# A change to a kernel

A Trainium2 kernel in Tile. Each change is traced through the code before it is run; then its result is given, and at the end why.

## The inputs

From the reference program:

~~~python
kernel_name = 'mk_xattn_ffn_d1_seqx_r4_ed9e60'
~~~

The reference program's inputs, by name, type and shape:

~~~text
x: float32 [2, 1024, 256]
ctx_1024: float32 [2, 154, 256]
L0_xattn_Wq: float32 [16, 256, 16]
L0_xattn_bq: float32 [16, 16]
L0_xattn_Wk: float32 [16, 256, 16]
L0_xattn_bk: float32 [16, 16]
L0_xattn_Wv: float32 [16, 256, 16]
L0_xattn_bv: float32 [16, 16]
L0_xattn_Wo: float32 [256, 256]
L0_xattn_bo: float32 [256]
L0_ffn_router_w: float32 [8, 256]
L0_ffn_w1: float32 [8, 1024, 256]
L0_ffn_w2: float32 [8, 256, 1024]
~~~

## The kernel

This version passes the check below. Lines that stand in the diff are not repeated here, as marked.

~~~python
from contextlib import ExitStack
import concourse.bass as bass
import concourse.tile as tile
from concourse import mybir
from concourse._compat import with_exitstack
from concourse.masks import make_identity
F32 = mybir.dt.float32
AF = mybir.ActivationFunctionType
ALU = mybir.AluOpType
AX = mybir.AxisListType
PSUM = bass.MemoryType.PSUM
P = 128
B, S, D = 2, 1024, 256
H, DK = 16, 16
SC = 154
KC = SC // 2
E, FF, TOPK = 8, 1024, 2
EPS = 1e-5
NT = B * S // P
TB = 4
NB = NT // TB
DC = D // P
HC = FF // P
HPC = P // DK
NR = B * S
# ... lines 26 to 31 stand in the diff
QG = H // QJ
QR = P // QJ
SM = P
SX = SC - P
@with_exitstack
def kernel_body(
    ctx: ExitStack,
    tc: tile.TileContext,
    x: bass.AP,
    cx: bass.AP,
    wq: bass.AP,
    wk: bass.AP,
    wv: bass.AP,
    wo: bass.AP,
    bq: bass.AP,
    bk: bass.AP,
    bv: bass.AP,
    bo: bass.AP,
    rw: bass.AP,
    w1: bass.AP,
    w2: bass.AP,
    out: bass.AP,
):
    nc = tc.nc
    const = ctx.enter_context(tc.tile_pool(name="const", bufs=1))
# ... lines 57 to 69 stand in the diff
    nc.sync.dma_start(out=cx_sb, in_=rows[0:SM])
    nc.sync.dma_start(out=cxr_sb, in_=rows[SM:SC])
    x_sb = []
    for n in range(NB):
        t = const.tile([P, TB, D], F32, name=f"x_sb{n}")
        x_sb.append(t)
    def load_x(n):
        rows = x[n * TB * P : (n + 1) * TB * P, :]
        nc.sync.dma_start(out=x_sb[n], in_=rows.rearrange("(i p) d -> p i d", p=P))
    def load(ap, shape, name):
        t = const.tile(shape, F32, name=name)
        nc.sync.dma_start(out=t, in_=ap)
        return t
    wk_sb = temp([P, DC, D], "wk_sb")
    nc.sync.dma_start(out=wk_sb, in_=wk)
    load_x(0)
    bkp = const.tile([P, QG], F32, name="bkp")
    bqp = const.tile([P, QG], F32, name="bqp")
    nc.vector.memset(bkp, 0.0)
    nc.vector.memset(bqp, 0.0)
    for src, dst in ((bk, bkp), (bq, bqp)):
        for j in range(QJ):
            for half in range(QG // DC):
                r = (half * QJ + j) * DK
                nc.sync.dma_start(
                    out=dst[j * QR : j * QR + DK, half : QG : QG // DC], in_=src[r : r + DK, :]
                )
    wv_sb = work.tile([P, DC, D], F32, tag="er", name="wv_sb", bufs=1)
    nc.sync.dma_start(out=wv_sb, in_=wv)
    wq_sb = temp([P, DC, D], "wq_sb")
    nc.sync.dma_start(out=wq_sb, in_=wq)
    bv_sb = load(bv.partition_broadcast(P), [P, D], "bv_sb")
    for n in range(1, NB):
        load_x(n)
    wop = const.tile([P, DC, D], F32, name="wop")
    for j in range(QJ):
        for gg in range(2):
            r = (gg * QJ + j) * DK
            nc.sync.dma_start(
                out=wop[j * QR + gg * DK : j * QR + (gg + 1) * DK, :, :], in_=wo[r : r + DK, :, :]
            )
    bo_sb = load(bo.partition_broadcast(P), [P, D], "bo_sb")
    rw_sb = load(rw, [P, DC, E], "rw_sb")
    ident = const.tile([P, P], F32, name="ident")
    make_identity(nc, ident)
    below = const.tile([P, P], F32, name="below")
    nc.gpsimd.memset(below, 1.0)
    nc.gpsimd.affine_select(
        out=below, in_=below, compare_op=ALU.is_gt, fill=0.0, base=0,
        pattern=[[1, P]], channel_multiplier=-1,
    )
    ones = const.tile([P, P], F32, name="ones")
    nc.gpsimd.memset(ones, 1.0)
    tok = const.tile([P, NT], I32, name="tok")
    nc.gpsimd.iota(tok, pattern=[[P, NT]], base=0, channel_multiplier=1)
    first = const.tile([P, E], F32, name="first")
    nc.gpsimd.iota(
        first, pattern=[[NR, E]], base=0, channel_multiplier=0,
        allow_small_or_imprecise_dtypes=True,
    )
    before = const.tile([P, E, E], F32, name="before")
    nc.gpsimd.memset(before, 1.0)
    nc.gpsimd.affine_select(
        out=before, in_=before, compare_op=ALU.is_gt, fill=0.0, base=0,
        pattern=[[1, E], [-1, E]], channel_multiplier=0,
    )
    upto = const.tile([P, E, E], F32, name="upto")
    nc.gpsimd.memset(upto, 1.0)
    nc.gpsimd.affine_select(
# ... lines 139 to 149 stand in the diff
        allow_small_or_imprecise_dtypes=True,
    )
    eps_sb = const.tile([P, 1], F32, name="eps_sb")
    nc.gpsimd.memset(eps_sb, EPS)
# ... lines 154 to 160 stand in the diff
    w2_sb = const.tile([P, E, HC * D], F32, name="w2_sb")
    def load_w2(e):
        nc.sync.dma_start(out=w2_sb[:, e, :], in_=w2[e].rearrange("p h d -> p (h d)"))
    def moments(mv, i, src):
        st = work.tile([P, nc.vector.BN_STATS_DIM], F32, tag="st", name="st", bufs=4)
        nc.vector.bn_stats(out=st, in_=src)
        nc.vector.bn_aggr(out=mv[:, i, :], in_=st)
    def inverse_deviation(mv, n, name):
        sd = work.tile([P, n], F32, tag=f"sd{name}", name=f"sd{name}")
        nc.scalar.activation(sd, mv[:, :, 1], AF.Sqrt, bias=eps_sb)
        r = work.tile([P, n], F32, tag=f"rs{name}", name=f"rs{name}")
        nc.vector.reciprocal(r, sd)
        return r
    def normalized(eng, src, mv, r, i):
        xn = work.tile([P, D], F32, tag="xn", name="xn", bufs=4)
        eng.tensor_scalar(
            xn, src, mv[:, i, 0:1], r[:, i : i + 1], ALU.subtract, ALU.mult
        )
        return xn
    mv1 = const.tile([P, NT, 2], F32, name="mv1")
    def first_norm(n):
        for i in range(TB):
# ... lines 183 to 189 stand in the diff
            eng.tensor_copy(
                dst[:, dc, :, :, 0:DK],
                src[:, dc, :].rearrange("p (g j k) -> p g j k", g=QG, j=QJ),
            )
    mark = const.tile([P, 1], F32, name="mark")
# ... lines 195 to 201 stand in the diff
            cols = slice(dc * P, (dc + 1) * P)
            nc.tensor.transpose(tp[:, b, 0:SM], cx_sb[:, b, cols], ident)
            nc.tensor.transpose(tp[:, b, SM:SC], cxr_sb[:, b, cols], ident[:SX, :SX])
        nc.vector.tensor_copy(cxT[:, dc], tp)
    kaug = const.tile([P, B, QG, SC], F32, name="kaug")
    for g in range(QG):
        kp = ps_one([P, B, SC], f"kp{g}")
        for dc in range(DC):
            nc.tensor.matmul(
                kp, wkp[:, dc, g].rearrange("p j k -> p (j k)"), cxT[:, dc],
                start=dc == 0, stop=dc == DC - 1,
            )
        nc.scalar.activation(kaug[:, :, g, :], kp, AF.Identity, bias=bkp[:, g : g + 1])
    krem = const.tile([P, B, QG, QJ, QR], F32, name="krem")
    nc.gpsimd.memset(krem, 0.0)
    for j in range(QJ):
        r = slice(j * QR, (j + 1) * QR)
        for b in range(B):
            nc.gpsimd.tensor_copy(krem[r, b, :, j, 0:SX], kaug[r, b, :, SM:SC])
    vaug = const.tile([P, B, QG, QJ, QR], F32, name="vaug")
# ... lines 222 to 228 stand in the diff
            nc.vector.tensor_copy(
                cxrT[:, dc, b, :, 0:SX],
                cxT[:, dc, b, SM:SC].unsqueeze(1).to_broadcast([P, QJ, SX]),
            )
    bv_v = bv_sb.rearrange("p (g j k) -> p g j k", g=QG, j=QJ)
    for b in range(B):
        vp = ps_one([P, D], f"vp{b}")
        for dc in range(DC):
            nc.tensor.matmul(
                vp, cxT[:, dc, b, 0:SM], wv_sb[:, dc, :], start=dc == 0, stop=dc == DC - 1
            )
        nc.vector.tensor_tensor(
            vaug[:, b, :, :, 0:DK], vp.rearrange("p (g j k) -> p g j k", g=QG, j=QJ), bv_v,
            ALU.add,
        )
        vr = ps_one([P, D], f"vr{b}")
        for dc in range(DC):
            nc.tensor.matmul(
                vr, cxrT[:, dc, b].rearrange("p j k -> p (j k)"), wv_sb[:, dc, :],
                start=dc == 0, stop=dc == DC - 1,
            )
        vr_v = vr.rearrange("p (g j k) -> p g j k", g=QG, j=QJ)
        for j in range(QJ):
            r = slice(j * QR, j * QR + SX)
            nc.vector.tensor_tensor(
                vrem[r, b, :, j, 0:DK], vr_v[r, :, j, :], bv_v[r, :, j, :], ALU.add
            )
            nc.vector.memset(vrem[r, b, :, j, DK:QR], 1.0)
    rs1 = [first_norm(n) for n in range(NB)]
    state: dict = {}
    def transposed(srcs, dst, name):
        for dc in range(DC):
            tp = ps_one([P, len(srcs) * P], f"{name}{dc}")
            for i, src in enumerate(srcs):
                nc.tensor.transpose(
                    tp[:, i * P : (i + 1) * P], src[:, dc * P : (dc + 1) * P], ident
                )
            if dc % 2:
                nc.scalar.copy(dst[:, dc, :], tp)
            else:
                nc.vector.tensor_copy(dst[:, dc, :], tp)
    def prep_norm(n):
        state["xn", n] = [
            normalized(nc.gpsimd, x_sb[n][:, i, :], mv1[:, n * TB : (n + 1) * TB, :], rs1[n], i)
            for i in range(TB)
        ]
    def prep_transpose(n):
        xnT = work.tile([P, DC, TB * P], F32, tag="xT", name=f"xnT{n}", bufs=1)
        transposed(state.pop(("xn", n)), xnT, f"xt{n}_")
        state["xnT", n] = xnT
    negmax = const.tile([P, TB, QG, QJ, QR], F32, name="negmax")
# ... lines 280 to 286 stand in the diff
            nc.tensor.matmul(
                qp, wqp[:, dc, g].rearrange("p j k -> p (j k)"), xnT[:, dc, :],
                start=dc == 0, stop=dc == DC - 1,
            )
# ... lines 291 to 313 stand in the diff
        for i in range(TB):
            nc.tensor.transpose(
                tp[:, i * P : (i + 1) * P],
# ... lines 317 to 334 stand in the diff
        for gg in range(2):
            g = half * 2 + gg
            nc.tensor.matmul(
                st[:, gg, :], krem[:, b, g].rearrange("p j k -> p (j k)"), q[:, g, :],
                start=True, stop=True,
            )
        et = work.tile([P, 2, TB * P], F32, tag="er", name=f"er{n}_{half}", bufs=1)
        nc.scalar.activation(et, st, AF.Exp)
        state["er", n, half] = et
# ... lines 344 to 350 stand in the diff
        av = ps_one([P, TB * P], f"av{n}_{g}")
        nc.tensor.matmul(
            av, vrem[:, b, g].rearrange("p j k -> p (j k)"), state["er", n, half][:, gg, :],
            start=True, stop=False,
        )
        for j in range(QJ):
            nc.tensor.matmul(
                av[j * QR : (j + 1) * QR, :], vaug[:, b, g, j, :],
                state["et", n, g, j // 2][:, j % 2, :], start=False, stop=True,
            )
        nc.vector.transpose(u[:, gg, :], av)
        if gg:
            uv = u.rearrange("p g (b r) -> p b g r", r=QR)
            rd = work.tile([P, TB * P // QR, 2], F32, tag="rd", name=f"rd{n}_{half}")
            nc.vector.reciprocal(rd, uv[:, :, :, DK])
            w = work.tile([P, TB * P], F32, tag="w", name=f"w{n}_{half}", bufs=1)
            shape = [P, TB * P // QR, 2, DK]
            nc.vector.tensor_tensor(
                w.rearrange("p (b g k) -> p b g k", g=2, k=DK), uv[:, :, :, 0:DK],
                rd.unsqueeze(3).to_broadcast(shape), ALU.mult,
            )
            nc.vector.transpose(state["catT", n][:, half, :], w)
    mv2 = const.tile([P, NT, 2], F32, name="mv2")
    def add_bias(n):
        nc.gpsimd.tensor_tensor(
            x_sb[n], x_sb[n], bo_sb.unsqueeze(1).to_broadcast([P, TB, D]), ALU.add
        )
    def project(n, half):
        catT = state["catT", n]
        op = ps_one([P, 2, D], f"op{n}_{half}")
        for ii in range(2):
            i = half * 2 + ii
            for c in range(DC):
                nc.tensor.matmul(
                    op[:, ii, :], catT[:, c, i * P : (i + 1) * P], wop[:, c, :],
                    start=c == 0, stop=c == DC - 1,
                )
        two = slice(half * 2, half * 2 + 2)
        nc.vector.tensor_tensor(x_sb[n][:, two, :], op, x_sb[n][:, two, :], ALU.add)
        for i in (half * 2, half * 2 + 1):
            t = n * TB + i
            acc = x_sb[n][:, i, :]
            nc.sync.dma_start(out=out[t * P : (t + 1) * P, :], in_=acc)
            moments(mv2, t, acc)
            state["acc", t] = acc
    def second_norm(n):
        mv = mv2[:, n * TB : (n + 1) * TB, :]
        r = inverse_deviation(mv, TB, "b")
        state["x2n", n] = [
            normalized(nc.vector, state.pop(("acc", n * TB + i)), mv, r, i) for i in range(TB)
        ]
    def second_transpose(n):
        x2n = state.pop(("x2n", n))
        for i in range(TB):
            t = n * TB + i
            nc.sync.dma_start(out=x2n_d[t * P : (t + 1) * P, :], in_=x2n[i])
        x2T = work.tile([P, DC, TB * P], F32, tag="xT", name=f"x2T{n}", bufs=1)
        transposed(x2n, x2T, f"x2t{n}_")
# ... lines 409 to 415 stand in the diff
            for dc in range(DC):
                nc.tensor.matmul(
                    lp[:, i, :], x2T[:, dc, i * P : (i + 1) * P], rw_sb[:, dc, :],
                    start=dc == 0, stop=dc == DC - 1,
                )
        shape = [P, TB, E]
        full = [P, TB, E, E]
        def small(s, name, dt=F32):
            return work.tile(s, dt, tag=name, name=f"{name}{n}", bufs=1)
        mx = small([P, TB], "mx")
        nc.vector.tensor_reduce(out=mx, in_=lp, axis=AX.X, op=ALU.max)
        pr = small(shape, "pr")
        nc.vector.tensor_tensor(pr, lp, mx.unsqueeze(2).to_broadcast(shape), ALU.subtract)
        nc.scalar.activation(pr, pr, AF.Exp)
        sm = small([P, TB], "sm")
        nc.vector.tensor_reduce(out=sm, in_=pr, axis=AX.X, op=ALU.add)
        nc.vector.reciprocal(sm, sm)
# ... lines 433 to 441 stand in the diff
        rank = small(shape, "rank")
        nc.vector.tensor_reduce(out=rank, in_=gt, axis=AX.X, op=ALU.add)
        took = small(shape, "took")
        nc.vector.tensor_scalar(took, rank, float(TOPK), None, ALU.is_lt)
        base = small(shape, "base")
# ... lines 447 to 452 stand in the diff
        row = small(shape, "row")
        nc.vector.tensor_tensor(row, pp, first.unsqueeze(1).to_broadcast(shape), ALU.add)
        rows = small([P, TB, TOPK], "rows")
        entry = work.tile([P, TB, TOPK, 2], F32, tag="entry", name=f"entry{n}")
        for k in range(TOPK):
            one = small(shape, f"one{k}")
            nc.vector.tensor_scalar(one, rank, float(k), None, ALU.is_equal)
            pick = small(shape, f"pick{k}")
            nc.vector.tensor_tensor(pick, one, row, ALU.mult)
            nc.vector.tensor_reduce(out=rows[:, :, k], in_=pick, axis=AX.X, op=ALU.add)
            nc.vector.tensor_tensor(pick, one, pr, ALU.mult)
            nc.vector.tensor_reduce(out=entry[:, :, k, 1], in_=pick, axis=AX.X, op=ALU.add)
            nc.vector.tensor_copy(
                entry.bitcast(I32)[:, :, k, 0], tok[:, n * TB : (n + 1) * TB]
            )
        rows_i = work.tile([P, TB, TOPK], I32, tag="rows_i", name=f"rows_i{n}")
        nc.vector.tensor_copy(rows_i, rows)
        for i in range(TB):
            for k in range(TOPK):
                ins = nc.gpsimd.indirect_dma_start(
                    out=tab_d,
                    out_offset=bass.IndirectOffsetOnAxis(ap=rows_i[:, i, k : k + 1], axis=0),
                    in_=entry[:, i, k, :],
                    in_offset=None,
# ... lines 477 to 649 stand in the diff
    def heads(w):
        return _rows(np, w.transpose(1, 0, 2).reshape(D, H * DK))
    return {
        "x": x.reshape(B * S, D),
        "cx": ctx_1024.reshape(B * SC, D),
        "wq": heads(Wq),
        "wk": heads(Wk),
        "wv": heads(Wv),
        "wo": _rows(np, Wo),
        "bq": bq.reshape(DC, P).T,
        "bk": bk.reshape(DC, P).T,
        "bv": bv.reshape(1, D),
        "bo": bo.reshape(1, D),
        "rw": _rows(np, router_w.T),
        "w1": w1.reshape(E, FF, DC, P).transpose(0, 3, 2, 1),
        "w2": w2.reshape(E, D, HC, P).transpose(0, 3, 2, 1),
    }
_INS = [
    "x", "ctx_1024", "L0_xattn_Wq", "L0_xattn_bq", "L0_xattn_Wk", "L0_xattn_bk",
    "L0_xattn_Wv", "L0_xattn_bv", "L0_xattn_Wo", "L0_xattn_bo", "L0_ffn_router_w",
    "L0_ffn_w1", "L0_ffn_w2",
]
_ORDER = ["x", "cx", "wq", "wk", "wv", "wo", "bq", "bk", "bv", "bo", "rw", "w1", "w2"]
def kernel(**inputs):
    import numpy as _np
    import concourse.bacc as _bacc
    import concourse.tile as _tile
    from concourse import mybir as _mybir
    from concourse.bass_utils import run_bass_kernel_spmd as _run
    nc = _bacc.Bacc("TRN2", target_bir_lowering=False, num_devices=1)
    laid = _laid_out(_np, *[_np.asarray(inputs[name]) for name in _INS])
    arrays, args = {}, []
    for name in _ORDER:
        a = _np.ascontiguousarray(laid[name])
        arrays[f"in_{name}_dram"] = a
        args.append(nc.dram_tensor(f"in_{name}_dram", a.shape, _mybir.dt.from_np(a.dtype), kind="ExternalInput").ap())
    args.append(nc.dram_tensor("out_0_dram", (B * S, D), _mybir.dt.float32, kind="ExternalOutput").ap())
    with _tile.TileContext(nc) as tc:
        kernel_body(tc, *args)
    r = _run(nc, [arrays], core_ids=[0])
    return r.results[0]["out_0_dram"].reshape(B, S, D)
~~~

## The check

Each version is built for the chip and then run in the instruction-level simulator with its race detector on. The run must end, and the outputs must be finite and agree with the reference within bounds. A version can fail by a data race, a semaphore race, a deadlock, NaN or inf, wrong values, a read of memory that it has not written, or a refusal by the build. The simulator fills memory that was never written with NaN and refuses most reads of bytes that still belong to an earlier tile. Tile gives a tile its slot at its first write; tiles of one tag take their slots in the order in which the code first writes them, while other ready work may be reordered; a deadlock over slots is found when the kernel is built. The race detector takes semaphore waits and drains, with what follows from them, as order. Queue order serves between TensorE's matmuls and transposes, except in the row-tile case below; on another engine it does not order a compute instruction's write after an earlier compute instruction's read, whatever the distance. It also counts as data races, when nothing orders them, two engines on one PSUM bank and 32-partition quadrant, reads included; two matmuls from different row tiles of one tiling mode into one bank and quadrant; and two Pool instructions in which different Q7 cores both read or both write the same 16 partitions, the cores being counted from each operand's start partition. A wait on an engine's compute instruction covers its earlier compute instructions. Most reads of SBUF or PSUM bytes last written under another tensor's name are refused, padding included.

## Change 1, to the kernel above

~~~diff
--- before.py
+++ after.py
@@ -26,6 +26,7 @@
 RPT = NR // P
 LAST = E * RPT
 NJ = TOPK * NR // P + E - 1
+FULL = {n: TOPK * n * TB - E + 1 for n in (2, 3)}
 NOBODY = 1 << 20
 I32 = mybir.dt.int32
 QJ = 4
@@ -57,13 +58,13 @@
     work = ctx.enter_context(tc.tile_pool(name="work", bufs=2))
     ps = ctx.enter_context(tc.tile_pool(name="ps", bufs=2, space=PSUM))
     def ps_two(name):
-        return ps.tile([P, 2, 512], F32, tag="two", name=name, bufs=3)
+        return ps.tile([P, 2, 512], F32, tag="two", name=name, bufs=2)
     def ps_one(shape, name):
-        return ps.tile(shape, F32, tag="one", name=name, bufs=2)
+        return ps.tile(shape, F32, tag="one", name=name, bufs=3)
+    def ps_y(shape, name):
+        return ps.tile(shape, F32, tag="y", name=name, bufs=1)
     def temp(shape, name):
-        return work.tile(shape, F32, tag="et", name=name, bufs=5)
-    def big(shape, name):
-        return work.tile(shape, F32, tag="big", name=name, bufs=3)
+        return work.tile(shape, F32, tag="et", name=name, bufs=4)
     cx_sb = temp([P, B, D], "cx_sb")
     cxr_sb = temp([SX, B, D], "cxr_sb")
     rows = cx.rearrange("(b s) d -> s b d", b=B)
@@ -139,11 +140,12 @@
         out=upto, in_=upto, compare_op=ALU.is_ge, fill=0.0, base=0,
         pattern=[[1, E], [-1, E]], channel_multiplier=0,
     )
-    many = const.tile([1, RPT], F32, name="many")
-    nc.gpsimd.iota(
-        many, pattern=[[P, RPT]], base=0, channel_multiplier=0,
-        allow_small_or_imprecise_dtypes=True,
-    )
+    many = const.tile([1, 2, RPT], F32, name="many")
+    for k, base in enumerate((1, P)):
+        nc.gpsimd.iota(
+            many[:, k, :], pattern=[[P, RPT]], base=base, channel_multiplier=0,
+            allow_small_or_imprecise_dtypes=True,
+        )
     jth = const.tile([1, NJ], F32, name="jth")
     nc.gpsimd.iota(
         jth, pattern=[[1, NJ]], base=0, channel_multiplier=0,
@@ -154,7 +156,7 @@
     dram = ctx.enter_context(tc.tile_pool(name="dram", bufs=1, space=bass.MemoryType.DRAM))
     x2n_d = dram.tile([NR, D], F32, name="x2n_d")
     tab_d = dram.tile([(LAST + 1) * P, 2], F32, name="tab_d")
-    nobody = temp([P, LAST + 1, 2], "nobody")
+    nobody = work.tile([P, LAST + 1, 2], F32, tag="hT", name="nobody")
     nc.gpsimd.memset(nobody, 0.0)
     nc.gpsimd.memset(nobody.bitcast(I32)[:, :, 0:1], NOBODY)
     nc.sync.dma_start(out=tab_d.rearrange("(p a) c -> p a c", p=P), in_=nobody)
@@ -183,7 +185,7 @@
             moments(mv1, n * TB + i, x_sb[n][:, i, :])
         return inverse_deviation(mv1[:, n * TB : (n + 1) * TB, :], TB, f"a{n}")
     wqp = const.tile([P, DC, QG, QJ, QR], F32, name="wqp")
-    wkp = temp([P, DC, QG, QJ, QR], "wkp")
+    wkp = work.tile([P, DC, QG, QJ, QR], F32, tag="hT", name="wkp")
     for eng, src, dst in ((nc.vector, wk_sb, wkp), (nc.gpsimd, wq_sb, wqp)):
         eng.memset(dst, 0.0)
         for dc in range(DC):
@@ -195,7 +197,7 @@
     nc.vector.tensor_reduce(out=mark, in_=ident[:, DK::QR], axis=AX.X, op=ALU.add)
     nc.vector.tensor_scalar(bkp, bkp, mark, None, ALU.add)
     nc.vector.tensor_scalar(bqp, bqp, DK**-0.5, None, ALU.mult)
-    cxT = const.tile([P, DC, B, SC], F32, name="cxT")
+    cxT = work.tile([P, DC, B, SC], F32, tag="u", name="cxT", bufs=1)
     for dc in range(DC):
         tp = ps_one([P, B, SC], f"tpc{dc}")
         for b in range(B):
@@ -222,7 +224,7 @@
     nc.gpsimd.memset(vaug, 1.0)
     vrem = const.tile([P, B, QG, QJ, QR], F32, name="vrem")
     nc.gpsimd.memset(vrem, 0.0)
-    cxrT = const.tile([P, DC, B, QJ, QR], F32, name="cxrT")
+    cxrT = work.tile([P, DC, B, QJ, QR], F32, tag="w", name="cxrT", bufs=1)
     nc.gpsimd.memset(cxrT, 0.0)
     for b in range(B):
         for dc in range(DC):
@@ -280,7 +282,7 @@
     nc.gpsimd.memset(negmax, 0.0)
     def prep_q(n, g):
         if g == 0:
-            state["q", n] = big([P, QG, TB * P], f"q{n}")
+            state["q", n] = work.tile([P, QG, TB * P], F32, tag="q", name=f"q{n}")
         xnT = state["xnT", n]
         qp = ps_one([P, TB * P], f"qp{n}_{g}")
         for dc in range(DC):
@@ -291,23 +293,26 @@
         nc.scalar.activation(
             state["q", n][:, g, :], qp, AF.Identity, bias=bqp[:, g : g + 1], scale=DK**-0.5
         )
-    def maxima(n, i, half, pair):
+    def maxima(n, i, half):
         b, q = n * TB * P // S, state["q", n]
-        sc = ps_two(f"mx{n}_{i}_{half}_{pair}")
-        g0, j0 = half * 2, pair * 2
-        for jj in range(2):
-            r = slice((j0 + jj) * QR, (j0 + jj) * QR + DK)
-            for gg in range(2):
+        g0 = half * 2
+        sc = [ps_two(f"mx{n}_{i}_{half}_{pair}") for pair in range(2)]
+        for gg in range(2):
+            for j in range(QJ):
+                r = slice(j * QR, j * QR + DK)
                 nc.tensor.matmul(
-                    sc[:, jj, gg * SC : (gg + 1) * SC],
+                    sc[j // 2][:, j % 2, gg * SC : (gg + 1) * SC],
                     q[r, g0 + gg, i * P : (i + 1) * P], kaug[r, b, g0 + gg, :],
                     start=True, stop=True,
                 )
-        nc.vector.tensor_reduce(
-            out=negmax[:, i, g0 : g0 + 2, j0 : j0 + 2, DK].rearrange("p g j -> p j g"),
-            in_=sc[:, :, 0 : 2 * SC].rearrange("p j (g s) -> p j g s", g=2),
-            axis=AX.X, op=ALU.max, negate=True,
-        )
+        for pair in range(2):
+            nc.vector.tensor_reduce(
+                out=negmax[:, i, g0 : g0 + 2, pair * 2 : pair * 2 + 2, DK].rearrange(
+                    "p g j -> p j g"
+                ),
+                in_=sc[pair][:, :, 0 : 2 * SC].rearrange("p j (g s) -> p j g s", g=2),
+                axis=AX.X, op=ALU.max, negate=True,
+            )
     def lower(n, g):
         q = state["q", n]
         tp = ps_one([P, TB * P], f"nm{n}_{g}")
@@ -317,18 +322,18 @@
                 negmax[:, i, g].rearrange("p j k -> p (j k)"), ident,
             )
         nc.vector.tensor_tensor(q[:, g, :], q[:, g, :], tp, ALU.add)
-    def exps(n, g, pair):
+    def exps(n, g):
         b, q = n * TB * P // S, state["q", n]
-        st = ps_two(f"st{n}_{g}_{pair}")
-        for jj in range(2):
-            j = pair * 2 + jj
+        st = [ps_two(f"st{n}_{g}_{pair}") for pair in range(2)]
+        for j in range(QJ):
             r = slice(j * QR, j * QR + DK + 1)
             nc.tensor.matmul(
-                st[:, jj, :], kaug[r, b, g, 0:SM], q[r, g, :], start=True, stop=True
-            )
-        et = temp([P, 2, TB * P], f"et{n}_{g}_{pair}")
-        nc.scalar.activation(et, st, AF.Exp)
-        state["et", n, g, pair] = et
+                st[j // 2][:, j % 2, :], kaug[r, b, g, 0:SM], q[r, g, :], start=True, stop=True
+            )
+        for pair in range(2):
+            et = temp([P, 2, TB * P], f"et{n}_{g}_{pair}")
+            nc.scalar.activation(et, st[pair], AF.Exp)
+            state["et", n, g, pair] = et
     def last_exps(n, half):
         b, q = n * TB * P // S, state["q", n]
         st = ps_two(f"sr{n}_{half}")
@@ -344,7 +349,7 @@
     def values(n, g):
         b, half, gg = n * TB * P // S, g // 2, g % 2
         if g == 0:
-            state["catT", n] = work.tile([P, DC, TB * P], F32, tag="catT", name=f"catT{n}")
+            state["catT", n] = work.tile([P, DC, TB * P], F32, tag="catT", name=f"catT{n}", bufs=1)
         if gg == 0:
             state["u", n, half] = work.tile([P, 2, TB * P], F32, tag="u", name=f"u{n}_{half}", bufs=1)
         u = state["u", n, half]
@@ -409,7 +414,7 @@
         state["x2T", n] = x2T
     seen = const.tile([P, E], F32, name="seen")
     nc.gpsimd.memset(seen, 0.0)
-    def route(n):
+    def logits(n):
         x2T = state.pop(("x2T", n))
         lp = ps_one([P, TB, E], f"lp{n}")
         for i in range(TB):
@@ -433,9 +438,9 @@
         nc.vector.tensor_tensor(pr, pr, sm.unsqueeze(2).to_broadcast(shape), ALU.mult)
         pj = pr.unsqueeze(2).to_broadcast(full)
         pe = pr.unsqueeze(3).to_broadcast(full)
-        gt = small(full, "gt")
+        gt = work.tile(full, F32, tag="xn", name=f"gt{n}", bufs=4)
         nc.vector.tensor_tensor(gt, pj, pe, ALU.is_gt)
-        eq = small(full, "eq")
+        eq = work.tile(full, F32, tag="xn", name=f"eq{n}", bufs=4)
         nc.vector.tensor_tensor(eq, pj, pe, ALU.is_equal)
         nc.vector.tensor_tensor(eq, eq, before.unsqueeze(1).to_broadcast(full), ALU.mult)
         nc.vector.tensor_tensor(gt, gt, eq, ALU.add)
@@ -447,6 +452,12 @@
         for i in range(TB):
             nc.vector.tensor_copy(base[:, i, :], seen)
             nc.vector.tensor_tensor(seen, seen, took[:, i, :], ALU.add)
+        state["routed", n] = pr, rank, took, base
+    def place(n):
+        pr, rank, took, base = state.pop(("routed", n))
+        shape = [P, TB, E]
+        def small(s, name, dt=F32):
+            return work.tile(s, dt, tag=name, name=f"{name}{n}", bufs=1)
         pp = ps_one([P, TB, E], f"pp{n}")
         nc.tensor.matmul(pp, below, took, start=True, stop=False)
         nc.tensor.matmul(pp, ones, base, start=False, stop=True)
@@ -477,173 +488,207 @@
                 )
                 tc.declare_no_dep(ins.ins, group="table", reason="distinct rows")
                 tc.add_to_no_dep_group("table", ins.ins)
-    def plan():
-        np_ = ps_one([P, E], "np")
+    done = const.tile([1, E + 1], F32, name="done")
+    nc.gpsimd.memset(done, 0.0)
+    def plan(first_j, count, full):
+        np_ = ps_one([P, E], f"np{first_j}")
         nc.tensor.matmul(np_, ones, seen, start=True, stop=True)
         def small(s, name, dt=F32):
-            return const.tile(s, dt, name=name)
+            return work.tile(s, dt, tag=name, name=f"{name}{first_j}", bufs=1)
         num = small([1, E], "num")
         nc.vector.tensor_copy(num, np_[0:1, :])
         cmp = small([1, E, RPT], "cmp")
         nc.vector.tensor_tensor(
             cmp, num.unsqueeze(2).to_broadcast([1, E, RPT]),
-            many.unsqueeze(1).to_broadcast([1, E, RPT]), ALU.is_gt,
+            many[:, int(full)].unsqueeze(1).to_broadcast([1, E, RPT]), ALU.is_ge,
         )
         til = small([1, E], "til")
         nc.vector.tensor_reduce(out=til, in_=cmp, axis=AX.X, op=ALU.add)
+        nc.vector.tensor_tensor(til, til, done[:, 0:E], ALU.subtract)
         part = small([1, E, E], "part")
         nc.vector.tensor_tensor(
             part, til.unsqueeze(1).to_broadcast([1, E, E]), upto[0:1], ALU.mult
         )
         end = small([1, E], "end")
         nc.vector.tensor_reduce(out=end, in_=part, axis=AX.X, op=ALU.add)
-        over = small([1, NJ, E], "over")
+        over = work.tile([1, NJ, E], F32, tag="over", name=f"over{first_j}", bufs=1)[:, 0:count, :]
         nc.vector.tensor_tensor(
-            over, jth.unsqueeze(2).to_broadcast([1, NJ, E]),
-            end.unsqueeze(1).to_broadcast([1, NJ, E]), ALU.is_ge,
-        )
-        which = small([1, 2, NJ], "which")
+            over, jth[:, 0:count].unsqueeze(2).to_broadcast([1, count, E]),
+            end.unsqueeze(1).to_broadcast([1, count, E]), ALU.is_ge,
+        )
+        which = const.tile([1, 2, count], F32, name=f"which{first_j}")
         nc.vector.tensor_reduce(out=which[:, 0, :], in_=over, axis=AX.X, op=ALU.add)
         nc.vector.tensor_scalar(which[:, 0, :], which[:, 0, :], float(E - 1), None, ALU.min)
-        free = small([1, E], "free")
-        nc.vector.tensor_scalar(free, til, -1.0, float(RPT), ALU.mult, ALU.add)
+        skip = small([1, E], "skip")
+        nc.vector.tensor_scalar(skip, til, -1.0, float(RPT), ALU.mult, ALU.add)
+        nc.vector.tensor_tensor(skip, skip, done[:, 0:E], ALU.subtract)
+        nc.vector.tensor_tensor(skip, skip, done[:, 1 : E + 1], ALU.add)
         nc.vector.tensor_tensor(
-            over, over, free.unsqueeze(1).to_broadcast([1, NJ, E]), ALU.mult
+            over, over, skip.unsqueeze(1).to_broadcast([1, count, E]), ALU.mult
         )
         nc.vector.tensor_reduce(out=which[:, 1, :], in_=over, axis=AX.X, op=ALU.add)
-        nc.vector.tensor_tensor(which[:, 1, :], which[:, 1, :], jth, ALU.add)
+        nc.vector.scalar_tensor_tensor(
+            out=which[:, 1, :], in0=jth[:, 0:count], scalar=done[:, 0:1], in1=which[:, 1, :],
+            op0=ALU.add, op1=ALU.add,
+        )
         nc.vector.tensor_scalar(which[:, 1, :], which[:, 1, :], float(LAST), None, ALU.min)
-        which_i = const.tile([1, 2, NJ], I32, name="which_i")
+        which_i = const.tile([1, 2, count], I32, name=f"which_i{first_j}")
         nc.vector.tensor_copy(which_i, which)
-        state["which"] = which_i
-    def first_stage(n):
-        return [(prep_norm, n), (prep_transpose, n)] + [(prep_q, n, g) for g in range(QG)]
-    def maxima_of(n):
-        return [(maxima, n, i, half, pair) for i in range(TB) for half in range(2) for pair in range(2)]
-    def lower_of(n):
-        return [(lower, n, g) for g in range(QG)]
-    def run(steps):
-        for what, *args in steps:
-            what(*args)
-    def mixed(main, fill):
-        at = 0
-        for k, step in enumerate(main):
-            run([step])
-            to = len(fill) * (k + 1) // len(main)
-            run(fill[at:to])
-            at = to
-    run(first_stage(0) + maxima_of(0) + lower_of(0))
-    for n in range(NB):
-        more = n + 1 < NB
-        mx = maxima_of(n + 1) if more else []
-        before_ = n - 1
-        for g in range(QG):
-            main = [(exps, n, g, 0), (exps, n, g, 1)]
-            if g % 2 == 0:
-                main.append((last_exps, n, g // 2))
-            if g:
-                main.append((values, n, g - 1))
-            elif n:
-                main.append((values, n - 1, QG - 1))
-            fill = []
-            if g == 0:
-                fill = (first_stage(n + 1) if more else []) + [(add_bias, n)]
-            elif g == 1:
-                fill = mx[:7] + ([(project, before_, 0), (project, before_, 1)] if n else [])
-            elif g == 2:
-                fill = mx[7:14] + ([(second_norm, before_), (second_transpose, before_)] if n else [])
-            else:
-                fill = mx[14:] + ([(route, before_)] if n else [])
-            mixed(main, fill + [(load_w2, n * 2 + g // 2)] * (g % 2))
-            if g == QG - 1 and more:
-                run(lower_of(n + 1))
-    run([(values, NB - 1, QG - 1), (project, NB - 1, 0), (project, NB - 1, 1)])
-    run([(second_norm, NB - 1), (second_transpose, NB - 1), (route, NB - 1)])
-    plan()
-    which = state["which"]
+        for k in range(count):
+            state["which", first_j + k] = which_i[:, :, k : k + 1]
+        if full:
+            nc.vector.tensor_tensor(end, end, til, ALU.subtract)
+            nc.vector.tensor_scalar(end, end, -1.0, float(count), ALU.mult, ALU.add)
+            nc.vector.tensor_scalar(end, end, 0.0, None, ALU.max)
+            nc.vector.tensor_tensor(end, end, til, ALU.min)
+            nc.vector.tensor_tensor(done[:, 0:E], done[:, 0:E], end, ALU.add)
     SP, PE = mybir.EngineType.SP, mybir.EngineType.PE
     xg = [const.tile([P, D], F32, name=f"xg{i}") for i in range(3)]
     ag = [const.tile([P, D], F32, name=f"ag{i}") for i in range(3)]
     for t in xg + ag:
         nc.gpsimd.memset(t, 0.0)
+    ents = const.tile([P, NJ, 2], F32, name="ents")
     def chosen(j, row, engine, most):
         return nc.values_load(
-            which[0:1, row, j : j + 1], engines=[engine], min_val=0, max_val=most,
+            state["which", j][0:1, row, :], engines=[engine], min_val=0, max_val=most,
             skip_runtime_bounds_check_because="clamped by plan()",
         )
+    def entries(j):
+        tile_ = chosen(j, 1, SP, LAST)
+        nc.sync.dma_start(out=ents[:, j, :], in_=tab_d[bass.ds(tile_ * P, P), :])
+    def row_of(j):
+        return bass.IndirectOffsetOnAxis(ap=ents.bitcast(I32)[:, j, 0:1], axis=0)
     def fetch(j):
-        tile_ = chosen(j, 1, SP, LAST)
-        ent = work.tile([P, 2], F32, tag="ent", name=f"ent{j}", bufs=6)
-        nc.sync.dma_start(out=ent, in_=tab_d[bass.ds(tile_ * P, P), :])
         e = chosen(j, 0, SP, E - 1)
-        w1t = big([P, DC, FF], f"w1_{j}")
+        w1t = work.tile([P, DC, FF], F32, tag="w1", name=f"w1_{j}")
         nc.sync.dma_start(out=w1t, in_=w1[bass.ds(e, 1)].rearrange("e p c f -> p (e c) f"))
         nc.gpsimd.indirect_dma_start(
-            out=xg[j % 3], out_offset=None, in_=x2n_d,
-            in_offset=bass.IndirectOffsetOnAxis(ap=ent.bitcast(I32)[:, 0:1], axis=0),
+            out=xg[j % 3], out_offset=None, in_=x2n_d, in_offset=row_of(j),
             bounds_check=NR - 1, oob_is_err=False,
         )
-        state["ent", j], state["w1", j] = ent, w1t
+        state["w1", j] = w1t
     def flip_rows(j):
         xgT = work.tile([P, DC, P], F32, tag="xgT", name=f"xgT{j}")
-        tp = ps_two(f"xgt{j}")[:, 0, 0 : DC * P].rearrange("p (c t) -> p c t", c=DC)
+        tp = ps_one([P, DC, P], f"xgt{j}")
         for dc in range(DC):
             nc.tensor.transpose(tp[:, dc, :], xg[j % 3][:, dc * P : (dc + 1) * P], ident)
         nc.vector.tensor_copy(xgT, tp)
         state["xgT", j] = xgT
-    def expand(j):
-        w1t, xgT = state.pop(("w1", j)), state.pop(("xgT", j))
-        hT = temp([P, HC, P], f"hT{j}")
-        hp = ps_two(f"hp{j}").rearrange("p h (q t) -> p (h q) t", t=P)
-        for hc in range(HC):
+    def expand(j, half):
+        if half == 0:
+            state["hT", j] = work.tile([P, HC, P], F32, tag="hT", name=f"hT{j}")
+        w1t, xgT, hT = state["w1", j], state["xgT", j], state["hT", j]
+        hp = ps_one([P, HC // 2, P], f"hp{j}_{half}")
+        for q in range(HC // 2):
+            hc = half * (HC // 2) + q
             for dc in range(DC):
                 nc.tensor.matmul(
-                    hp[:, hc, :], w1t[:, dc, hc * P : (hc + 1) * P], xgT[:, dc, :],
+                    hp[:, q, :], w1t[:, dc, hc * P : (hc + 1) * P], xgT[:, dc, :],
                     start=dc == 0, stop=dc == DC - 1,
                 )
-            if hc % 4 == 3:
-                part = slice(hc - 3, hc + 1)
-                nc.scalar.activation(hT[:, part, :], hp[:, part, :], AF.Gelu)
-        state["hT", j] = hT
+        nc.scalar.activation(hT[:, half * (HC // 2) : (half + 1) * (HC // 2), :], hp, AF.Gelu)
     def gather_sum(j):
-        ent = state["ent", j]
         nc.gpsimd.indirect_dma_start(
-            out=ag[j % 3], out_offset=None, in_=out,
-            in_offset=bass.IndirectOffsetOnAxis(ap=ent.bitcast(I32)[:, 0:1], axis=0),
+            out=ag[j % 3], out_offset=None, in_=out, in_offset=row_of(j),
             bounds_check=NR - 1, oob_is_err=False,
         )
-    def contract(j):
-        hT, ent = state.pop(("hT", j)), state.pop(("ent", j))
-        e = chosen(j, 0, PE, E - 1)
-        yp = ps_one([P, D], f"yp{j}")
+    def contract(j, half):
+        hT = state["hT", j]
+        if half == 0:
+            state["e", j] = chosen(j, 0, PE, E - 1)
+            state["yp", j] = ps_y([P, D], f"yp{j}")
+        e, yp = state["e", j], state["yp", j]
         flat = w2_sb.rearrange("p e f -> p (e f)")
-        for hc in range(HC):
+        for hc in range(half * (HC // 2), (half + 1) * (HC // 2)):
             nc.tensor.matmul(
                 yp, hT[:, hc, :], flat[:, bass.ds(e * (HC * D) + hc * D, D)],
                 start=hc == 0, stop=hc == HC - 1,
             )
+        if half == 0:
+            return
         nc.vector.scalar_tensor_tensor(
-            out=ag[j % 3], in0=yp, scalar=ent[:, 1:2], in1=ag[j % 3],
+            out=ag[j % 3], in0=yp, scalar=ents[:, j, 1:2], in1=ag[j % 3],
             op0=ALU.mult, op1=ALU.add,
         )
         nc.gpsimd.indirect_dma_start(
-            out=out, in_=ag[j % 3], in_offset=None,
-            out_offset=bass.IndirectOffsetOnAxis(ap=ent.bitcast(I32)[:, 0:1], axis=0),
+            out=out, in_=ag[j % 3], in_offset=None, out_offset=row_of(j),
             bounds_check=NR - 1, oob_is_err=False,
         )
-    fetch(0)
-    fetch(1)
-    flip_rows(0)
-    for j in range(NJ):
-        if j + 2 < NJ:
-            fetch(j + 2)
-        if j + 1 < NJ:
-            flip_rows(j + 1)
-        expand(j)
-        if j:
-            contract(j - 1)
-        gather_sum(j)
-    contract(NJ - 1)
+    def run(steps):
+        for what, *args in steps:
+            what(*args)
+    def first_stage(n):
+        return [(prep_norm, n), (prep_transpose, n)] + [(prep_q, n, g) for g in range(QG)]
+    def maxima_of(n):
+        return [(maxima, n, i, half) for i in range(TB) for half in range(2)]
+    def lower_of(n):
+        return [(lower, n, g) for g in range(QG)]
+    def middle(n):
+        p, m = n - 1, n + 1
+        more = m < NB
+        q = first_stage(m) if more else []
+        mx = maxima_of(m) if more else []
+        yield from [(exps, n, 0)] + ([(values, p, QG - 1)] if n else [])
+        yield from [(last_exps, n, 0)]
+        if n:
+            yield from [(project, p, 0), (project, p, 1), (second_norm, p)]
+        yield from q[:2] + [(load_w2, n * 2), (exps, n, 1), (values, n, 0)]
+        yield from ([(second_transpose, p)] if n else []) + q[2:4]
+        yield from ([(logits, p)] if n else []) + q[4:]
+        yield from [(exps, n, 2), (values, n, 1)] + mx[:2]
+        yield from ([(place, p)] if n else [])
+        yield from [(last_exps, n, 1)] + mx[2:4]
+        if p == 1:
+            yield from tiles_from(0, FULL[2])
+        if p == 2:
+            yield from tiles_from(FULL[2], FULL[3] - FULL[2])
+        yield from [(add_bias, n), (load_w2, n * 2 + 1), (exps, n, 3)] + mx[4:6]
+        yield from [(values, n, 2)] + mx[6:]
+        yield from lower_of(m) if more else []
+    def tiles_from(j0, count):
+        return [(plan, j0, count, True)] + [(entries, j) for j in range(j0, j0 + count)]
+    def last():
+        n = NB - 1
+        yield from [(values, n, QG - 1), (project, n, 0), (project, n, 1), (second_norm, n)]
+        yield from [(second_transpose, n), (logits, n), (place, n)]
+    def experts(j0, j1):
+        for j in range(j0, j1):
+            first, final = j == j0, j == j1 - 1
+            if first:
+                yield [(fetch, k) for k in range(j, min(j + 2, j1))] + [(flip_rows, j)]
+            yield ([(fetch, j + 2)] if j + 2 < j1 else []) + [(expand, j, 0)]
+            yield ([] if final else [(flip_rows, j + 1)]) + [(expand, j, 1)]
+            if first:
+                yield [(gather_sum, j)]
+            else:
+                yield [(contract, j - 1, 0)]
+                yield [(contract, j - 1, 1), (gather_sum, j)]
+        yield [(contract, j1 - 1, 0), (contract, j1 - 1, 1)]
+    def both(steps, parts, every):
+        k = 0.0
+        for step in steps:
+            run([step])
+            k += every
+            while k >= 1:
+                k -= 1
+                run(next(parts, []))
+    run(first_stage(0) + maxima_of(0) + lower_of(0))
+    for n in range(2):
+        run(middle(n))
+    parts = experts(0, FULL[3])
+    steps = list(middle(2))
+    known = max(k for k, step in enumerate(steps) if step[0] is entries) + 1
+    run(steps[: known + 4])
+    both(steps[known + 4 :], parts, 1.0)
+    both(middle(3), parts, 0.6)
+    both(last(), parts, 1.5)
+    for part in parts:
+        run(part)
+    plan(FULL[3], NJ - FULL[3], False)
+    for j in range(FULL[3], NJ):
+        entries(j)
+    for part in experts(FULL[3], NJ):
+        run(part)
 def _rows(np, a):
     return a.reshape(-1, P, a.shape[-1]).transpose(1, 0, 2)
 def _laid_out(np, x, ctx_1024, Wq, bq, Wk, bk, Wv, bv, Wo, bo, router_w, w1, w2):
~~~

### Trace

1. The hunks, in order.
- `FULL` = {2: 16-8+1 = 9, 3: 24-8+1 = 17}; `NJ` = 32+7 = 39.
- PSUM tags: `two` 3 to 2 slots, `one` 2 to 3, new `y` 1. SBUF: `et` 5 to 4, `big` replaced by `q` and `w1`.
- `many` gains a second row (bases 1 and 128).
- `nobody` and `wkp` move to tag `hT`; `cxT` to `u`; `cxrT` to `w`; `gt` and `eq` to `xn`; `catT` gets one slot.
- `maxima` and `exps` now write two `two` tiles per call, visiting all four row tiles.
- `route` is split into `logits` and `place`.
- `plan` runs three times with `done`; entries go to `ents`.
- `expand` and `contract` are halved; `flip_rows` and `expand` use tag `one`.
- The step order is rewritten in `middle`, `last`, `experts` and `both`.

2. PSUM space. `two` is 2*512*4 = 4096 B, two banks, so 2*2 + 3 + 1 = 8 banks. `hp` is 4*128*4 = 2048 B, one bank. This fits exactly.

3. Row tiles in one bank. In `maxima`, `sc[j // 2][:, j % 2, ...]` gives j=0,1 the two banks of `sc[0]` and j=2,3 those of `sc[1]`. For gg=1 each j returns to its own bank from the same row tile. The second `start=True` there clears bits but not the finished gg=0 data. `exps` uses the same map. Every row tile has its own bank, as the Trainium skill's PSUM page demands of concurrent row tiles.

4. SBUF space, in bytes per partition with tiles rounded to 32.
- Const: w2 65536, x_sb 16384, negmax 8192, xg/ag 6144, kaug 4928, krem, vaug, vrem and wqp 4096 each, wop 2048, bv and bo 2048, ident, below and ones 1536, `before` and `upto` 512, mv1 and mv2 256, which pairs 704, ents 320, the rest about 656. Total about 125,650.
- Work: et, q and w1 16384 each, hT 8192, er, xT, xn, u and catT 4096 each, w and xgT 2048 each, plan 2144, route small tiles 1248, the rest about 1,220. Total about 86,530.
- Sum about 212,190, against about 208 KiB, about 212,800. About 600 B remain. The Trainium skill calls 208 KiB approximate, so this is thin, but no overflow is shown.

5. Setup tags. `nobody` and `wkp` take the two `hT` slots; the table DMA and the kp matmuls free them well before `hT0`. `cxT` in `u` is freed by the kp, vp and vr matmuls and the copies into `cxrT`, all written before `u0_0`. `et` in setup: cx_sb, cxr_sb, wk_sb, wq_sb are four tiles in four slots. Nothing loops there.

6. `xn`, four slots (`tag="xn", name="xn", bufs=4`). Users are now `prep_norm` (4 tiles), `second_norm` (4 tiles) and `logits` (2 tiles). Question: is each group of four released before the next group is needed?

Before the change, `first_stage(n + 1)` ran whole at g=0, and `second_norm` was followed directly by `second_transpose` at g=2. So each group's consumer came before the next group's first write.

After it, `middle(0)` has n=0: no `second_norm`. `prep_norm(1)` and `prep_transpose(1)` are adjacent in `q[:2]`, so the group is freed.

`middle(1)` has p=0, m=2. The code order is:
- `exps(1,0)`, `values(0,3)`, `last_exps(1,0)`, `project(0,0)`, `project(0,1)`
- `second_norm(0)`: four `xn` tiles, filling all four slots
- `q[:2]` = `prep_norm(2)`: four more `xn` tiles; then `prep_transpose(2)`
- `load_w2`, `exps(1,1)`, `values(1,0)`
- `second_transpose(0)`: the reader of the first four.

7. Can the second group obtain slots? The first write of `prep_norm(2)`'s tile 0 needs one of the four `x2n` tiles to be released. Their readers are all in `second_transpose(0)`: the DMA `nc.sync.dma_start(out=x2n_d[...], in_=x2n[i])` and the transposes into `ps_one` tiles `x2t0_0` and `x2t0_1`.

Could `second_transpose(0)` be scheduled ahead, as ready work? Its DMAs could. Its transposes first-write tiles of PSUM tag `one`. In that tag the code order is `xt2_0`, `xt2_1` (from `prep_transpose(2)`), then `av1_0`, then `x2t0_0`, `x2t0_1`. Tiles of one tag are first written in code order, so `x2t0_0` cannot be written before `xt2_0`.

The first write of `xt2_0` is the transpose of `prep_norm(2)`'s tile 0, which has no slot. The cycle is:
xn(2)[0] waits for release of one of the four x2n(0) tiles; each of them waits for its transpose into `x2t0_0`; that waits for the first write of `xt2_0`; that waits for xn(2)[0].

The third `one` buffer does not help, since the block is order, not count. Tag `xT` (`bufs=1`) adds a second loop: `xnT2` is first written before `x2T0`, whose copies free the `x2t0` banks.

8. Could the `xn` order be swapped so `prep_norm(2)` comes first? `second_norm(0)` writes its four `xn` tiles earlier in code, on VectorE, and `prep_norm(2)` follows on Pool. Order within the tag is fixed by the code, whatever the engine. `run(middle(n))` consumes the generator as yielded, and `q` is non-empty because m=2 is below NB=4. The cycle does not depend on data or timing.

9. Remaining places. `plan`: with `full`, `many` row 1 and `is_ge` count full tiles (num at least 128, 256, ...); the last call uses bases 1, 129, ..., counting partial tiles too. At least 9 full tiles are known after two batches: 16 tiles' worth of entries over 8 experts leaves at most 7 lost to partials. The clipping by `max 0` and `min til` advances `done` by exactly `count`. `skip` adds RPT - til - done[e] + done[e+1] per passed expert, and `done[:, 0:1]` starts expert 0, so row tiles come out consistent.

`contract` keeps `yp` across two halves in `y` with one slot; the STT reads it before the next `yp`. The DVE operands there are legal: one PSUM tensor, and a [P,1] scalar from `ents`.

10. Weighing. Space is tight but shown to fit, and the row tiles are clean. The cycle in `middle(1)` between tag `xn` and tag `one` is certain on every schedule that keeps tag order, and it is met while the kernel is built, before any value exists. The forecast is a deadlock over slots.

Verdict before the run: it deadlocks (chance of passing: 6 in 100).

### Result

The version deadlocked.

~~~text
DeadlockException: Deadlock detected!
Tile xn_795 (needed by I-796, InstTensorScalarPtr from kernel.py::178) is waiting for a slot of tag 'xn' (without tag= or offset=, a tile's tag is its name) of pool 'work' (bufs=4); all of that tag's slots are held by xn_787, xn_789, xn_791, xn_793.
Tile et1_2_0_913 (needed by I-914, InstActivation from kernel.py::335) is waiting for a slot of tag 'et' of pool 'work' (bufs=4); all of that tag's slots are held by et1_0_0_734, et1_0_1_736, et1_1_0_823, et1_1_1_825.
If the tiles on a line above must be live at the same time, raise bufs= for their tag or give some of them another tag.
  line 732, in kernel: with _tile.TileContext(nc) as tc:
~~~

## Trying a fix

Steps 6 and 7 found this: xn_795 is a `prep_norm(2)` tile, and xn_787 to xn_793 are `second_norm(0)`'s. et1_2_0_913 waits behind the same cycle. The `xT` slot also requires all `prep_q` before `second_transpose`, so the repair moves `second_norm` there too.

~~~diff
--- before.py
+++ after.py
@@ -632,8 +632,8 @@
         yield from [(last_exps, n, 0)]
         if n:
-            yield from [(project, p, 0), (project, p, 1), (second_norm, p)]
-        yield from q[:2] + [(load_w2, n * 2), (exps, n, 1), (values, n, 0)]
-        yield from ([(second_transpose, p)] if n else []) + q[2:4]
-        yield from ([(logits, p)] if n else []) + q[4:]
+            yield from [(project, p, 0), (project, p, 1)]
+        yield from q[:2] + [(load_w2, n * 2), (exps, n, 1), (values, n, 0)] + q[2:]
+        if n:
+            yield from [(second_norm, p), (second_transpose, p), (logits, p)]
         yield from [(exps, n, 2), (values, n, 1)] + mx[:2]
         yield from ([(place, p)] if n else [])
~~~

Each `xn` group is now consumed before the next one, and `xnT2` is last read before `x2T0` is written, so both loops close. The step count before each `plan` is unchanged, so `fetch(9)` still follows its plan. A risk that the deadlock may have hidden is `fetch(j + 2)`, which waits for a `w1` slot until `expand(j, 1)`; that wait depends on nothing later. Chance of passing: 77 in 100.

The patched version passed the check.

The pass confirms that the new order breaks the slot cycle and that the space and the `w1` wait hold; it was not run on a chip. The patch cures the fault for the check. "requires all `prep_q` before `second_transpose`" is too strong: `second_transpose` and `logits` before `prep_transpose` would also serve. Given up is the interleaving of `prep_q` with those two steps; the pools and the expert overlap stay.

## Why change 1 failed

The deciding rule comes with the check: tiles of one tag are first written in the order of the code. A full tag therefore gets a slot back only if the readers that free it need no place, in any tag, behind a tile that waits for that slot. Before the change, `first_stage(n + 1)` ran whole at g=0, and no `xn` user stood between `second_norm` and `second_transpose`.

On a chip. The build stops while the instructions are being ordered, so no program exists and nothing reaches a chip.

The trace in hindsight. Steps 6 and 7 decided it, with the right cause and the right pair of tags.

Step 6 has a slip: `second_norm` "was followed directly by `second_transpose` at g=2" fails for n=3. There `mx` is empty, `fill` has two steps against four in `main`, and `last_exps` and `values` run between them. No `xn` user stands there, so the argument holds. Step 5 has a slip too: the `vr` matmuls read `cxrT`, not `cxT`, so they free the slot of `w` and have no part in freeing `u`.

Step 7 names a real second loop over `xT`, but "whose copies free the `x2t0` banks" is not what closes it, since `x2t0_0`, `x2t0_1` and one `qp` tile fit in three slots. `x2T0` waits for the last reader of `xnT2`, in `prep_q(2, 3)`. In tag `one`, `qp2_2` and `qp2_3` stand behind `lp0`, and the matmuls into `lp0` read `x2T0`. Moving `second_norm` alone would have left this loop. The trace did not foresee the `et` wait.

The patched version keeps the pools and `maxima`, which settles the space of steps 2 and 4 and the row tiles of step 3.

To carry over. When steps that share a pool tag are reordered, list for each tag the first writes in code order, and check that the readers which free a full group of slots do not themselves need a later place, in any tag, behind a tile whose first write depends, directly or through other waits, on the tile that waits for the slot.
